# A change to a kernel

A Trainium2 kernel in raw Bass. Each change is traced through the code before it is run; then its result is given, and at the end why.

## The inputs

From the reference program:

~~~python
kernel_name = 'mk_xattn_ffn_d1_seqx_r2_a49de9'
~~~

The reference program's inputs, by name, type and shape:

~~~text
x: float32 [2, 2048, 512]
ctx_768: float32 [2, 77, 384]
L0_xattn_Wq: float32 [512, 512]
L0_xattn_Wk: float32 [384, 512]
L0_xattn_Wv: float32 [384, 512]
L0_xattn_Wo: float32 [512, 512]
L0_xattn_bo: float32 [512]
L0_ffn_gate_w: float32 [8, 512]
L0_ffn_w1: float32 [8, 512, 2048]
L0_ffn_w2: float32 [8, 2048, 512]
~~~

## The kernel

This version passes the check below. Parts that the changes do not touch are left out, as marked.

~~~python
import concourse.bass as bass
from concourse import mybir
from concourse.alu_op_type import AluOpType as ALU
from contextlib import ExitStack
F32 = mybir.dt.float32
F32R = mybir.dt.float32r
BF16 = mybir.dt.bfloat16
U32 = mybir.dt.uint32
ACT = mybir.ActivationFunctionType
AX = mybir.AxisListType
P = 128
B, S, D = 2, 2048, 512
H, HD = 8, 64
J, CK = 77, 384
E, F = 8, 2048
CAP = 2 * S // E
KD, KC, KF = D // P, CK // P, F // P
HJ = H * J
HALF = HJ // 2
MAIN, REST = 6 * J, 2 * J
PAIR = 2 * J
CH = [(c * P, min(P, HJ - c * P)) for c in range(-(-HJ // P))]
NCH = len(CH)
WC = NCH * P
TPB = 2
NT = S // P
NBLK = B * NT // TPB
COLS = B * E
CT = CAP // P
EPS = 1e-5
CAND = 3
ROUNDS = 15
NV = 5
def xattn_expert_choice(nc, x, ctx, wq, wk, wv, wo, bo, gate_w, w1, w2, out):
    xn2_rows = nc.dram_tensor("xn2_rows", (B * S, D), F32, kind="Internal").ap()
# ... lines 36 to 40 left out
    with top:
        def sb(scope, name, shape, dt=F32):
            return scope.enter_context(nc.sbuf_tensor(name, shape, dt))
        def sem(name):
            return top.enter_context(nc.semaphore(name))
# ... lines 46 to 60 left out
        XB = sb(top, "XB", [P, 2, TPB, D])
        XN = sb(top, "XN", [P, TPB, D])
# ... lines 63 to 71 left out
        ps = top.enter_context(nc.psum_tensor("ps", [P, 8, 512], F32))
# ... lines 73 to 99 left out
        G, GF = 4, KF // 4
# ... lines 101 to 105 left out
        AH = sb(attn, "AH", [P, B, KD, HJ], F32R)
        AL = sb(attn, "AL", [P, B, KD, HJ], F32R)
        BH = sb(attn, "BH", [P, B, NCH, D], F32R)
        BL = sb(attn, "BL", [P, B, NCH, D], F32R)
# ... lines 110 to 123 left out
        CONSTS = 9
# ... lines 125 to 136 left out
        def fold_bufs(n):
            kind, b, c = folds[n]
            pair = ps[:, 2 * (n % 4):2 * (n % 4) + 2, :]
            if kind == "A":
                src = pair[:, :, 0:HALF]
                hi, lo = (t[:, b, c, :].rearrange("p (h j) -> p h j", h=2) for t in (AH, AL))
            else:
                src = pair[:, 0, :]
                hi, lo = BH[:, b, c, :], BL[:, b, c, :]
            return src, hi, lo
        d_x = [sem(f"d_x{i}") for i in range(2)]
        d_xr = [sem(f"d_xr{i}") for i in range(2)]
        d_x1 = [sem(f"d_x1{i}") for i in range(2)]
        d_xn2 = [sem(f"d_xn2{i}") for i in range(2)]
        (v_st1, v_mv1, g_ve1, g_rs1, g_nb1, a_xn, p_xT, a_xTh, v_xTl, p_s, v_max, v_nmax, a_exp, v_rec, g_prob,
         p_pT, a_tails, v_tails, a_pTh, v_pTl, p_o, g_xr, v_x1, v_st2, v_mv2, g_ve2, g_rs2, g_nb2, a_xn2, p_xn2T,
         a_xn2T, p_g, v_gmax, v_gsub, a_gexp, v_gsum, v_grec, v_gate) = (sem(n) for n in (
             "v_st1 v_mv1 g_ve1 g_rs1 g_nb1 a_xn p_xT a_xTh v_xTl p_s v_max v_nmax a_exp v_rec g_prob "
             "p_pT a_tails v_tails a_pTh v_pTl p_o g_xr v_x1 v_st2 v_mv2 g_ve2 g_rs2 g_nb2 a_xn2 p_xn2T a_xn2T p_g "
             "v_gmax v_gsub a_gexp v_gsum v_grec v_gate").split())
        def sp_setup(sp):
            sp.dma_start(ctx_sb[:], ctx.rearrange("b j c -> j b c")).then_inc(d_ctx, 16)
# ... lines 159 to 191 left out
        def pe_setup(pe):
# ... lines 193 to 228 left out
            for n, (kind, b, c) in enumerate(folds):
# ... lines 230 to 236 left out
                else:
                    lo, hi = c * P, (c + 1) * P
                    ts = [t for t in range(KD) if t * PAIR < hi and (t + 1) * PAIR > lo]
                    for t in ts:
                        last = nc.tensor.matmul(ps[:, 2 * (n % 4), :], vx[:, b, t, lo:hi], wo_sb[:, t, :],
                                                start=(t == ts[0]), stop=(t == ts[-1]))
                last.then_inc(p_fold, 1)
        def act_setup(act):
            act_normalise(act, XB[:, 0], rs1, nb1, XN, g_nb1, a_xn, 0)
            act_xTh(act, 0)
            for n in range(len(folds)):
                act.wait_ge(p_fold, n + 1)
                src, hi, _ = fold_bufs(n)
                nc.scalar.activation(hi, src, ACT.Copy).then_inc(e_hi, 1)
        def dve_setup(dve):
# ... lines 252 to 262 left out
            for m, (dst, step, bank) in enumerate(((kx, 0, 2), (vx, PAIR, 4))):
# ... lines 264 to 266 left out
                for t in range(KD):
                    for h in range(2):
                        at = step * t + h * J
                        last = nc.vector.tensor_copy(
                            dst[h * HD:(h + 1) * HD, :, t, at:at + J],
                            ps[h * HD:(h + 1) * HD, bank + t // 2,
                               (t % 2) * B * J:(t % 2 + 1) * B * J].rearrange("p (b j) -> p b j", b=B))
# ... lines 274 to 286 left out
        XR = sb(tiles, "XR", [P, 2, TPB, D])
        PR = sb(tiles, "PR", [P, TPB, H, J])
        pTh = sb(tiles, "pTh", [P, TPB, NCH, P], F32R)
        pTl = sb(tiles, "pTl", [P, TPB, NCH, P], F32R)
        X1 = sb(tiles, "X1", [P, 2, TPB, D])
        XN2 = sb(tiles, "XN2", [P, 2, TPB, D])
        xn2T = sb(tiles, "xn2T", [P, TPB, D])
        st2 = sb(tiles, "st2", [P, TPB, 6])
        mv2 = sb(tiles, "mv2", [P, TPB, 2])
        rs2 = sb(tiles, "rs2", [P, TPB])
        ve2 = sb(tiles, "ve2", [P, TPB])
        nb2 = sb(tiles, "nb2", [P, TPB])
        nmax = sb(tiles, "nmax", [P, TPB, H])
        smax = sb(tiles, "smax", [P, TPB, H])
# ... lines 301 to 307 left out
        FIRST, LAST = -1, NBLK
        LOOP = (4, NBLK // B + 2)
        def steps(eng, body):
            for i in range(FIRST, LOOP[0]):
                body(i, i % 2, i // 2, lambda n: 0 <= n < NBLK)
            with eng.Fori(LOOP[0] // 2, LOOP[1] // 2, 1) as k:
                for u in range(2):
                    body(2 * k + u, u, k, lambda n: True)
            for i in range(LOOP[1], LAST + 1):
                body(i, i % 2, i // 2, lambda n: 0 <= n < NBLK)
        def transposed(i, has):
            return has(i + 1) and not at(i, -1)
        def tile_scores(t):
            return ps[:, 2 * t:2 * t + 2, 0:HALF].rearrange("p s (h j) -> p s h j", j=J)
        TAIL = CH[-1][1]
        tails = ps[0:TAIL, 1:3, HALF:HALF + P]
        gate_sc = ps[:, 3, HALF:HALF + TPB * E].rearrange("p (t e) -> p t e", e=E)
        gate_sc7 = ps[:, 7, 0:TPB * E].rearrange("p (t e) -> p t e", e=E)
        (s_init, s_bits, s_cand, s_hit, s_cnt, s_tot, s_kept, s_best, s_thr, s_link, s_mask, s_before, s_placed, s_vals, h_hot,
         h_used, h_found, h_fsum, h_idx) = (sem(n) for n in (
             "s_init s_bits s_cand s_hit s_cnt s_tot s_kept s_best s_thr s_link s_mask s_before s_placed s_vals h_hot "
             "h_used h_found h_fsum h_idx").split())
        SLOTS = 3
        GATED = NBLK // B + 2
        CHOICE = GATED + ROUNDS // SLOTS
        def at(i, n):
            return isinstance(i, int) and i == n
        def round_at(i, slot):
            if not isinstance(i, int):
                return None
            k = (i - GATED) * SLOTS + slot - (SLOTS - 1)
            return k if 0 <= k < ROUNDS else None
        def choice(bank):
            inside, sums = ps[:, bank, 128:128 + E * NT], ps[:, bank, 256:256 + E * NT]
            return inside, sums, ps[:, bank, 384:384 + E * CAND], ps[:, bank, 416:416 + NV * CT]
        BANK = (0, 7)
        def round_bank(b, k):
            return BANK[1] if b == 1 else 0 if k % SLOTS == 0 else 3
        chained = [0]
        def link(ins):
            chained[0] += 1
            ins.then_inc(s_link, 1)
            nc.vector.wait_ge(s_link, chained[0])
        def u32(t):
            return t[:].bitcast(U32)
        def spread(t):
            return t[:].unsqueeze(2).broadcast_to([P, E, NT])
        def each_cand(t):
            return t.unsqueeze(2).broadcast_to([P, E, CAND])
        def dve_narrow(dve, b, k):
            n = b * ROUNDS + k + 1
            counts = choice(round_bank(b, k))[2].rearrange("p (e m) -> p e m", m=CAND)
            dve.wait_ge(s_tot, n)
            nc.vector.scalar_tensor_tensor(out=kept[:], in0=counts, scalar=float(CAP), in1=cand[:],
                                           op0=ALU.is_ge, op1=ALU.mult).then_inc(s_kept, 1)
            dve.wait_ge(s_kept, n)
            nc.vector.tensor_reduce(best[:], kept[:], AX.X, ALU.max).then_inc(s_best, 1)
            dve.wait_ge(s_best, n)
            nc.vector.tensor_tensor(thr[:], thr[:], best[:], ALU.max).then_inc(s_thr, 1)
        def dve_round(dve, b, k):
            n = b * ROUNDS + k + 1
            if k == 0:
                dve.wait_ge(v_gate, (b + 1) * (NBLK // B))
                if b == 0:
                    nc.vector.memset(chain[:], 1.0)
                    link(nc.vector.memset(hit[:, 0, 0, 0:1], 0.0))
                    nc.vector.memset(chain[:, :, 0:1], 0.0)
                for m in range(CAND):
                    nc.vector.memset(bits[:, :, m:m + 1], 2.0 ** (32 * m - 95))
                nc.vector.memset(thr[:], 0.0).then_inc(s_init, 1)
                dve.wait_ge(s_init, b + 1)
            else:
                dve_narrow(dve, b, k - 1)
                dve.wait_ge(s_thr, n - 1)
                dve.wait_ge(s_bits, n - 1)
            nc.vector.tensor_tensor(u32(cand), each_cand(u32(thr)), u32(bits), ALU.bitwise_or).then_inc(s_cand, 1)
            dve.wait_ge(s_cand, n)
            shape = [P, E, CAND, NT]
            nc.vector.tensor_tensor(hit[:], probs[:, b].unsqueeze(2).broadcast_to(shape),
                                    cand[:].unsqueeze(3).broadcast_to(shape), ALU.is_ge).then_inc(s_hit, 1)
            nc.vector.tensor_scalar(u32(bits), u32(bits), 2, None, ALU.logical_shift_right).then_inc(s_bits, 1)
            dve.wait_ge(s_hit, n)
            with nc.allow_low_precision(reason="counts up to 16 are exact in bfloat16"):
                nc.vector.tensor_reduce(cnt[:], hit[:].rearrange("p e m t -> p (e m) t"), AX.X,
                                        ALU.add).then_inc(s_cnt, 1)
        def pe_round(pe, b, k):
            pe.wait_ge(s_cnt, b * ROUNDS + k + 1)
            nc.tensor.matmul(choice(round_bank(b, k))[2], ones_bf[:], cnt[:], start=True, stop=True).then_inc(s_tot, 1)
        def dve_masks(dve, b):
            dve_narrow(dve, b, ROUNDS - 1)
            dve.wait_ge(s_thr, (b + 1) * ROUNDS)
            nc.vector.tensor_tensor(tied[:], probs[:, b], spread(thr), ALU.is_equal)
            link(nc.vector.tensor_tensor(above[:], probs[:, b], spread(thr), ALU.is_gt))
            with nc.allow_low_precision(reason="counts up to 16 are exact in bfloat16"):
                nc.vector.tensor_reduce(cnt[:, 0:E], above[:], AX.X, ALU.add).then_inc(s_mask, 1)
        def pe_before(pe, b, m):
            pe.wait_ge(s_mask, 2 * b + m + 1)
            inside, sums, counts, _ = choice(BANK[b])
            if m == 0:
                nc.tensor.matmul(counts[:, 0:E], ones_bf[:], cnt[:, 0:E], start=True, stop=True)
            flat = (tied, chosen)[m][:].rearrange("p c t -> p (c t)")
            nc.tensor.matmul(inside, before_bf[:], flat, start=True, stop=True)
            nc.tensor.matmul(sums, ones_bf[:], flat, start=True, stop=True).then_inc(s_before, 1)
        def dve_places(dve, b, m):
            dve.wait_ge(s_before, 2 * b + m + 1)
            inside, sums, _, _ = choice(BANK[b])
            link(nc.vector.tensor_tensor_scan(run[:].rearrange("p c t -> p (c t)"),
                                              chain[:].rearrange("p c t -> p (c t)"), sums, 0.0, ALU.mult, ALU.add))
            link(nc.vector.tensor_tensor(run2[:], run[:], sums.rearrange("p (c t) -> p c t", t=NT), ALU.subtract))
            nc.vector.tensor_tensor(place[:], run2[:], inside.rearrange("p (c t) -> p c t", t=NT),
                                    ALU.add).then_inc(s_placed, 1)
            dve.wait_ge(s_placed, 2 * b + m + 1)
        def dve_chosen(dve, b):
            dve.wait_ge(s_before, 2 * b + 1)
            nc.vector.tensor_scalar(room[:], choice(BANK[b])[2][:, 0:E], -1.0, float(CAP), ALU.mult, ALU.add)
            dve_places(dve, b, 0)
            link(nc.vector.tensor_tensor(q1[:], place[:], spread(room), ALU.is_lt))
            link(nc.vector.tensor_tensor(q2[:], q1[:], tied[:], ALU.mult))
            nc.vector.tensor_tensor(chosen[:], q2[:], above[:], ALU.add).then_inc(s_mask, 1)
        def dve_gate_parts(b):
            prob = probs[:, b]
            link(nc.vector.tensor_copy(gp[0][:], prob))
            link(nc.vector.tensor_tensor(rest1[:], prob, gp[0][:], ALU.subtract))
            link(nc.vector.tensor_copy(gp[1][:], rest1[:]))
            link(nc.vector.tensor_tensor(rest2[:], rest1[:], gp[1][:], ALU.subtract))
            link(nc.vector.tensor_copy(gp[2][:], rest2[:]))
        def dve_rows(dve, b):
            link(nc.vector.tensor_scalar(q1[:], place[:], float(P), None, ALU.is_ge))
            link(nc.vector.scalar_tensor_tensor(out=q2[:], in0=place[:], scalar=float(2 * P), in1=q1[:],
                                                op0=ALU.is_ge, op1=ALU.add))
            link(nc.vector.scalar_tensor_tensor(out=quarter[:], in0=place[:], scalar=float(3 * P), in1=q2[:],
                                                op0=ALU.is_ge, op1=ALU.add))
            link(nc.vector.scalar_tensor_tensor(out=q1[:], in0=quarter[:], scalar=float(-P), in1=place[:],
                                                op0=ALU.mult, op1=ALU.add))
            link(nc.vector.scalar_tensor_tensor(out=q2[:], in0=q1[:], scalar=1.0, in1=chosen[:],
                                                op0=ALU.add, op1=ALU.mult))
            link(nc.vector.tensor_scalar(row[:, b], q2[:], -1.0, None, ALU.add))
        def dve_vals(b, e0, e1):
            n0, n1 = e0 * NT, e1 * NT
            shape = [P, n1 - n0, CT]
            def each(t):
                return t.unsqueeze(2).broadcast_to(shape)
            quarters = inq[:].rearrange("p c t q -> p (c t) q")[:, n0:n1, :]
            link(nc.vector.tensor_tensor(quarters, each(quarter[:].rearrange("p c t -> p (c t)")[:, n0:n1]),
                                         quarter_iota[:].unsqueeze(1).broadcast_to(shape), ALU.is_equal))
            numbers = [part_iota[:].broadcast_to([P, n1 - n0]), tile_iota[:, b].rearrange("p e t -> p (e t)")[:, n0:n1],
                       *(g[:].rearrange("p c t -> p (c t)")[:, n0:n1] for g in gp)]
            for v, number in enumerate(numbers):
                last = nc.vector.tensor_tensor(vals[:, b, e0:e1, :, v, :].rearrange("p c t q -> p (c t) q"),
                                               quarters, each(number), ALU.mult)
            last.then_inc(s_vals, 1)
# ... lines 459 to 462 left out
        def dve_one_hot(c):
            shape = [P, NT, P]
            nc.vector.tensor_tensor(hot[:], rows_flat[:, bass.ds(c * NT, NT)].unsqueeze(2).broadcast_to(shape),
                                    col_iota[:].unsqueeze(1).broadcast_to(shape), ALU.is_equal).then_inc(h_hot, 1)
        def pe_lookup(pe, c, bank):
            pe.wait_ge(h_hot, c + 1)
            for t in range(NT):
                last = nc.tensor.matmul(choice(bank)[3], hot[:, t, :],
                                        vals_flat[:, bass.ds(c * (NT * NV * CT) + t * NV * CT, NV * CT)],
                                        start=(t == 0), stop=(t == NT - 1))
            last.then_inc(h_used, 1)
        def dve_found(dve, c, bank):
            dve.wait_ge(h_used, c + 1)
            nc.vector.tensor_copy(found[:].rearrange("p v q -> p (v q)"), choice(bank)[3]).then_inc(h_found, 1)
            dve.wait_ge(h_found, c + 1)
            nc.vector.tensor_tensor(fsum[:], found[:, 2, :], found[:, 3, :], ALU.add).then_inc(h_fsum, 1)
            nc.vector.scalar_tensor_tensor(out=flat_idx[:, bass.ds(c * CT, CT)], in0=found[:, 1, :], scalar=float(P),
                                           in1=found[:, 0, :], op0=ALU.mult, op1=ALU.add)
            dve.wait_ge(h_fsum, c + 1)
            nc.vector.tensor_tensor(flat_gate[:, bass.ds(c * CT, CT)], fsum[:], found[:, 4, :],
                                    ALU.add).then_inc(h_idx, 1)
# ... lines 484 to 494 left out
        def passed(eng, sem, value):
            eng.wait_ge(sem, value)
            eng.sem_inc(f_passed, 1)
        def sp_weights(sp, i, e, g, wait):
            a, b = w1_g[e, :, :, g * GF * P:(g + 1) * GF * P], w2_g[e, :, g * GF:(g + 1) * GF, :]
            if wait:
                passed(sp, f_w2l, i * KF + (g - 1) * GF)
            sp.dma_start(w1_raw[:, g % 2], a).then_inc(f_raw[g % 2], 16)
            sp.dma_start(w2_raw[:, g % 2], b).then_inc(f_raw[g % 2], 16)
        def sp_attention(sp):
            def step(i, u, half, has):
# ... lines 506 to 512 left out
                for kind, n in lanes:
# ... lines 514 to 525 left out
                    else:
                        to1, to2, done = out_blk[n], xn2_blk[n], sp.snap(n + 1)
                        sp.wait_ge(v_x1, done)
                        sp.dma_start(to1, X1[:, u]).then_inc(d_x1[u], 16)
                        sp.wait_ge(a_xn2, done)
                        sp.dma_start(to2, XN2[:, u]).then_inc(d_xn2[u], 16)
            def has_(has, n):
                return has(n) if isinstance(n, int) else True
            def early(i, n, k):
                return n >= k if isinstance(n, int) else True
# ... lines 536 to 548 left out
        def pool_rstd(pool, mv, ve, rs, nb, ready, mid, scaled, done, used, n):
            pool.wait_ge(ready, n + 1)
            if not isinstance(n, int) or n > 0:
                pool.wait_ge(used, n)
            pool.tensor_tensor(nb[:], mv[:, :, 0], minus_c[:], ALU.mult)
            pool.tensor_tensor(ve[:], mv[:, :, 1], eps_c[:], ALU.add).then_inc(mid, 1)
            pool.wait_ge(mid, n + 1)
            pool.tensor_tensor(rs[:], ve[:], pow_c[:], ALU.pow).then_inc(scaled, 1)
            pool.wait_ge(scaled, n + 1)
            pool.tensor_tensor(nb[:], nb[:], rs[:], ALU.mult).then_inc(done, 1)
        def pool_gather(pool, i, first):
            if not first:
                passed(pool, f_rows, i * CT * 16)
            pool.wait_ge(h_idx, i + 1)
            pool.tensor_copy(gidx[:], flat_idx[:, bass.ds(i * CT, CT)]).then_inc(f_gidx, 1)
            passed(pool, f_gidx, i + 1)
            if first:
                pool.wait_ge(a_xn, NBLK)
                for u in range(2):
                    pool.wait_ge(d_xn2[u], 16 * NBLK // B // 2)
            else:
                passed(pool, f_tr, i * KD)
# ... lines 571 to 575 left out
        def pool_attention(pool):
            def step(i, u, half, has):
                if has(i - 1):
                    if at(i, 1):
                        pool.wait_ge(d_bo, 16 * TPB)
                    pool.wait_ge(d_xr[1 - u], 16 * half + 16 * u)
                    pool.tensor_tensor(XR[:, 1 - u], XR[:, 1 - u], bo_rows[:], ALU.add).then_inc(g_xr, 1)
                if at(i, NBLK):
                    pool_gather(pool, 0, True)
                if has(i - 2):
                    pool_rstd(pool, mv2, ve2, rs2, nb2, v_mv2, g_ve2, g_rs2, g_nb2, a_xn2, i - 2)
                if has(i + 2):
                    pool_rstd(pool, mv1, ve1, rs1, nb1, v_mv1, g_ve1, g_rs1, g_nb1, a_xn, i + 2)
# ... lines 589 to 594 left out
        def act_gate_exp(act, n):
            act.wait_ge(v_gsub, n + 1)
            nc.scalar.activation(gexp[:], gsub[:], ACT.Exp).then_inc(a_gexp, 1)
        def act_xn2T(act, n):
            act.wait_ge(p_xn2T, n + 1)
            nc.scalar.activation(xn2T[:], ps[:, 6:8, :], ACT.Copy).then_inc(a_xn2T, 1)
        def act_normalise(act, src, rs, nb, dst, ready, done, n):
            act.wait_ge(ready, n + 1)
            for t in range(TPB):
                last = nc.scalar.activation(dst[:, t, :], src[:, t, :], ACT.Identity, bias=nb[:, t:t + 1],
                                            scale=rs[:, t:t + 1])
            last.then_inc(done, 1)
        def act_xTh(act, n):
            act.wait_ge(p_xT, n + 1)
            nc.scalar.activation(xTh[:], ps[:, 6:8, :], ACT.Copy).then_inc(a_xTh, 1)
        def act_attention(act):
            def exp(i, t):
                act.wait_ge(v_nmax, 2 * i + t + 1)
                for h in range(H):
                    last = nc.scalar.activation(PR[:, t, h, :], tile_scores(t)[:, h // 4, h % 4, :], ACT.Exp,
                                                bias=nmax[:, t, h:h + 1], scale=HD ** -0.5,
                                                accum_out=ssum[:, t * H + h:t * H + h + 1])
                last.then_inc(a_exp, 1)
            def step(i, u, half, has):
                if has(i - 1):
                    act.wait_ge(p_pT, i)
                    nc.scalar.activation(pTh[0:TAIL, :, NCH - 1, :], tails, ACT.Copy).then_inc(a_tails, 1)
                    nc.scalar.activation(pTh[:, :, 0:NCH - 1, :],
                                         ps[:, 6:8, :].rearrange("p t (c q) -> p t c q", q=P),
                                         ACT.Copy).then_inc(a_pTh, 1)
                if has(i - 3):
                    act_gate_exp(act, i - 3)
                if has(i):
                    exp(i, 0)
                if transposed(i, has):
                    act_xTh(act, i + 1)
                if has(i - 2):
                    if not isinstance(i, int) or i >= 4:
                        act.wait_ge(d_xn2[u], 16 * half - 16)
                    act_normalise(act, X1[:, u], rs2, nb2, XN2[:, u], g_nb2, a_xn2, i - 2)
                if has(i):
                    exp(i, 1)
                if has(i + 2):
                    act_normalise(act, XB[:, u], rs1, nb1, XN, g_nb1, a_xn, i + 2)
                if has(i - 2):
                    act_xn2T(act, i - 2)
            steps(act, step)
        def stats(src, st, done):
            for t in range(TPB):
                last = nc.vector.bn_stats(st[:, t, :], src[:, t, :])
            last.then_inc(done, 1)
        def aggregate(st, mv, done):
            for t in range(TPB):
                last = nc.vector.bn_aggr(mv[:, t, :], st[:, t, :])
            last.then_inc(done, 1)
        def dve_gate_scores(dve, n, scores):
            dve.wait_ge(p_g, n + 1)
            nc.vector.tensor_reduce(gmax[:], scores, AX.X, ALU.max).then_inc(v_gmax, 1)
            dve.wait_ge(v_gmax, n + 1)
            nc.vector.tensor_tensor(gsub[:], scores, gmax[:].unsqueeze(2).broadcast_to([P, TPB, E]),
                                    ALU.subtract).then_inc(v_gsub, 1)
        def dve_gate(dve, n):
            dve.wait_ge(a_gexp, n + 1)
            nc.vector.tensor_reduce(gsum[:], gexp[:], AX.X, ALU.add).then_inc(v_gsum, 1)
            dve.wait_ge(v_gsum, n + 1)
            nc.vector.reciprocal(grec[:], gsum[:]).then_inc(v_grec, 1)
            dve.wait_ge(v_grec, n + 1)
            b, pair = n // (NBLK // B), n % (NBLK // B) if isinstance(n, int) else n & (NBLK // B - 1)
            flat = probs[:].rearrange("p b e t -> p (b e t)")
            for t in range(TPB):
                to = b * (E * NT) + pair * TPB + t
                last = nc.vector.tensor_scalar(flat[:, bass.ds(to, E, step=NT)], gexp[:, t, :],
                                               grec[:, t:t + 1], None, ALU.mult)
            last.then_inc(v_gate, 1)
        def dve_x1(dve, n, u, stored):
            dve.wait_ge(p_o, n + 1)
            dve.wait_ge(g_xr, n + 1)
            if stored is not None:
                dve.wait_ge(d_x1[u], stored)
            nc.vector.tensor_tensor(X1[:, u], ps[:, 4:6, :], XR[:, u], ALU.add).then_inc(v_x1, 1)
        def dve_xTl(dve, n):
            dve.wait_ge(a_xTh, n + 1)
            nc.vector.tensor_tensor(xTl[:], ps[:, 6:8, :], xTh[:].bitcast(F32), ALU.subtract).then_inc(v_xTl, 1)
        def dve_attention(dve):
            def maximum(i, t):
                dve.wait_ge(p_s, 2 * i + t + 1)
                nc.vector.tensor_reduce(smax[:, t, :].rearrange("p (s h) -> p s h", s=2), tile_scores(t),
                                        AX.X, ALU.max).then_inc(v_max, 1)
                dve.wait_ge(v_max, 2 * i + t + 1)
                nc.vector.tensor_scalar(nmax[:, t, :], smax[:, t, :], -HD ** -0.5, None,
                                        ALU.mult).then_inc(v_nmax, 1)
            def step(i, u, half, has):
                if round_at(i, 0) is not None:
                    dve_round(dve, 0, round_at(i, 0))
                if at(i, CHOICE + 1):
                    dve_places(dve, 0, 1)
                    dve_rows(dve, 0)
                if has(i - 1):
# ... lines 693 to 697 left out
                    nc.vector.tensor_tensor(pTl[:, :, 0:NCH - 1, :],
                                            ps[:, 6:8, :].rearrange("p t (c q) -> p t c q", q=P),
                                            pTh[:, :, 0:NCH - 1, :].bitcast(F32), ALU.subtract).then_inc(v_pTl, 1)
                if round_at(i, 1) is not None:
                    dve_round(dve, 0, round_at(i, 1))
                if has(i - 3) and not at(i, CHOICE + 1):
                    dve_gate_scores(dve, i - 3, gate_sc)
                if has(i - 2):
                    dve_x1(dve, i - 2, u, 16 * half - 16 if not isinstance(i, int) or i >= 4 else None)
                if at(i, CHOICE + 1):
                    dve_vals(0, 0, 1)
                    dve_one_hot(0)
                    dve_found(dve, 0, BANK[0])
                    dve_gate_scores(dve, i - 3, gate_sc)
                if has(i):
                    maximum(i, 0)
                if has(i - 2):
                    dve.wait_ge(v_x1, i - 1)
                    stats(X1[:, u], st2, v_st2)
                if has(i + 2):
                    dve.wait_ge(d_x[u], 16 * half + 32)
# ... lines 719 to 727 left out
                if has(i + 2):
                    dve.wait_ge(v_st1, i + 3)
                if at(i, CHOICE):
                    dve.wait_ge(p_s, 2 * i + 2)
                    dve_masks(dve, 0)
# ... lines 733 to 736 left out
                if has(i - 3):
                    dve_gate(dve, i - 3)
                if transposed(i, has):
                    dve_xTl(dve, i + 1)
                if has(i):
                    for t in range(TPB):
                        dve.wait_ge(a_exp, 2 * i + t + 1)
                        nc.vector.reciprocal(srec[:, t * H:(t + 1) * H],
                                             ssum[:, t * H:(t + 1) * H]).then_inc(v_rec, 1)
                if round_at(i, 2) is not None:
                    dve_round(dve, 0, round_at(i, 2))
                if at(i, GATED + 1):
                    dve_gate_parts(0)
                if at(i, CHOICE):
                    dve_chosen(dve, 0)
            steps(dve, step)
            dve_x1(dve, NBLK - 1, (NBLK - 1) % 2, 16 * (NBLK // 2 - 1))
            dve.wait_ge(v_x1, NBLK)
            stats(X1[:, (NBLK - 1) % 2], st2, v_st2)
            dve.wait_ge(g_nb2, NBLK - 1)
            dve.wait_ge(v_st2, NBLK)
            aggregate(st2, mv2, v_mv2)
        def pe_xT():
            for t in range(TPB):
                for dk in range(KD):
                    last = nc.tensor.transpose(ps[:, 6 + t, dk * P:(dk + 1) * P],
                                               XN[:, t, dk * P:(dk + 1) * P], ident[:])
            last.then_inc(p_xT, 1)
        def pe_gate(scores):
            for t in range(TPB):
                for dk in range(KD):
                    last = nc.tensor.matmul(scores[:, t, :], xn2T[:, t, dk * P:(dk + 1) * P], gwT[:, dk, :],
                                            start=(dk == 0), stop=(dk == KD - 1))
            last.then_inc(p_g, 1)
        def pe_xn2T(u):
            for t in range(TPB):
                for dk in range(KD):
                    last = nc.tensor.transpose(ps[:, 6 + t, dk * P:(dk + 1) * P],
                                               XN2[:, u, t, dk * P:(dk + 1) * P], ident[:])
            last.then_inc(p_xn2T, 1)
        def pe_attention(pe):
            def three(psum, pairs, **kw):
                n = len(pairs)
                for k, (wh, wl, mh, ml) in enumerate(pairs):
                    nc.tensor.matmul(psum, wh, mh, start=(k == 0), stop=False, **kw)
                    nc.tensor.matmul(psum, wh, ml, start=False, stop=False, **kw)
                    last = nc.tensor.matmul(psum, wl, mh, start=False, stop=(k == n - 1), **kw)
                return last
            def second_norm(i, u, has):
                pe.wait_ge(a_xn2, i - 1)
                if has(i + 1):
                    pe.wait_ge(v_xTl, i + 2)
                pe_xn2T(u)
            def step(i, u, half, has):
                if round_at(i - 1, 2) is not None:
                    pe_round(pe, 0, round_at(i - 1, 2))
                if at(i, CHOICE + 1):
                    pe_before(pe, 0, 1)
                if has(i - 1):
                    pe.wait_ge(g_prob, 2 * i - 1)
                    if has(i - 3):
                        pe.wait_ge(a_xn2T, i - 2)
                    elif has(i):
                        pe.wait_ge(v_xTl, i + 1)
# ... lines 801 to 808 left out
                if has(i - 3):
                    pe.wait_ge(a_xn2T, i - 2)
                    pe_gate(gate_sc)
                if round_at(i, 0) is not None:
                    pe_round(pe, 0, round_at(i, 0))
                if at(i, 0):
                    pe.wait_ge(e_lo, len(folds))
                if has(i):
# ... lines 817 to 824 left out
                    for t in range(TPB):
                        for part in range(2):
                            if has(i - 1) and (t, part) == (0, 1):
                                pe.wait_ge(v_tails, i)
                            if has(i - 3) and (t, part) == (1, 1):
                                pe.wait_ge(v_gsub, i - 2)
                            if round_at(i, 1) is not None and (t, part) == (1, 1):
                                pe_round(pe, 0, round_at(i, 1))
                            last = three(ps[:, 2 * t + part, 0:HALF],
# ... lines 834 to 837 left out
                        last.then_inc(p_s, 1)
                if transposed(i, has):
                    pe.wait_ge(a_xn, i + 2)
                    if has(i - 1):
                        pe.wait_ge(v_pTl, i)
                    pe_xT()
                if has(i - 1):
                    pe.wait_ge(v_pTl, i)
                    if has(i - 2):
                        pe.wait_ge(v_x1, i - 1)
                    n = i - 1
                    if isinstance(n, int):
                        batch = n // (NBLK // B)
                        base = [(batch * NCH + c) * D for c in range(NCH)]
                    else:
                        base0 = pe.snap(n // (NBLK // B) * (NCH * D))
                        base = [base0 + c * D for c in range(NCH)]
                    fh, fl = (m[:].rearrange("p b k n -> p (b k n)") for m in (BH, BL))
                    for t in range(TPB):
                        last = three(ps[:, 4 + t, :],
                                     [(pTh[0:k, t, c, :], pTl[0:k, t, c, :],
                                       fh[0:k, bass.ds(base[c], D)], fl[0:k, bass.ds(base[c], D)])
                                      for c, (_, k) in enumerate(CH)])
                        if t == 0 and has(i - 2) and not at(i, NBLK):
                            second_norm(i, u, has)
                        if t == 0 and at(i, CHOICE):
                            pe.wait_ge(a_exp, 2 * i + 1)
                            pe_before(pe, 0, 0)
                        if t == 0 and at(i, CHOICE + 1):
                            pe.wait_ge(s_vals, 1)
                            pe_lookup(pe, 0, BANK[0])
                    last.then_inc(p_o, 1)
                elif has(i - 2):
                    second_norm(i, u, has)
                if at(i, CHOICE + 1):
                    second_norm(i, u, has)
            steps(pe, step)
        tiles.close()
        attn.close()
        ffn = ExitStack()
        SLOTS1, SLOTS2 = 4, 8
        w1h = sb(ffn, "w1h", [P, SLOTS1, KD, P], F32R)
        w1l = sb(ffn, "w1l", [P, SLOTS1, KD, P], F32R)
        w2h = sb(ffn, "w2h", [P, SLOTS2, D], F32R)
        w2l = sb(ffn, "w2l", [P, SLOTS2, D], F32R)
        eTh = sb(ffn, "eTh", [P, 2, KD, CAP], F32R)
        eTl = sb(ffn, "eTl", [P, 2, KD, CAP], F32R)
        hf = sb(ffn, "hf", [P, 2, CAP])
        hh = sb(ffn, "hh", [P, 4, CAP], F32R)
        hl = sb(ffn, "hl", [P, 4, CAP], F32R)
        Y = sb(ffn, "Y", [P, CT, D])
        flat_eTh = eTh[:].rearrange("p b k n -> p (b k n)")
        flat_eTl = eTl[:].rearrange("p b k n -> p (b k n)")
        EB = KD * CAP
        def columns(eng, body):
            body(0, True)
            body(1, True)
            with eng.Fori(2, COLS - 1, 1) as i:
                body(i, True)
            body(COLS - 1, False)
        ROUNDS_AT = range(2, 2 + ROUNDS)
        CHOICE_AT = ROUNDS_AT[-1] + 1
        LOOKUP = 3
        TURNS = tuple(range(KF // 2, KF, 2))
        def sp_experts(sp):
            for g in range(2, G):
                sp_weights(sp, 0, 0, g, True)
            with sp.Fori(1, COLS, 1) as i:
                for g in range(G):
                    sp_weights(sp, i, i & (E - 1), g, True)
        def pool_experts(pool):
            def body(i, more):
                if more:
                    pool_gather(pool, i + 1, False)
                pool.tensor_copy(sidx[:], flat_idx[:, bass.ds(i * CT, CT)]).then_inc(f_sidx, 1)
                passed(pool, f_sidx, i + 1)
                for c in range(CT):
                    if c < CT // 2:
                        passed(pool, f_yd, i * (CT // 2) + c + 1)
                    else:
                        passed(pool, f_ya, i * (CT // 2) + c - CT // 2 + 1)
                    pool.indirect_dma_start(out=out_rows,
                                            out_offset=bass.IndirectOffsetOnAxis(ap=sidx[:, c:c + 1], axis=0),
                                            in_=Y[:, c, :], in_offset=None, compute_op=ALU.add,
                                            ).then_inc(f_scat, 16)
                passed(pool, f_scat, (i + 1) * CT * 16)
                pool.sem_inc(f_yfree, 1)
            pool_rstd(pool, mv2, ve2, rs2, nb2, v_mv2, g_ve2, g_rs2, g_nb2, a_xn2, NBLK - 1)
            for u in range(2):
                pool.wait_ge(d_xn2[u], 16 * NBLK // 2)
                pool.wait_ge(d_x1[u], 16 * NBLK // 2)
            columns(pool, body)
        def act_experts(act):
            def weights(i, f, wait1, wait2):
                g, j = divmod(f, GF)
                if j == 0:
                    act.wait_ge(f_raw[g % 2], 64 * i + 32 * (g // 2 + 1))
                if wait1 is not None:
                    act.wait_ge(f_up, wait1)
                nc.scalar.activation(w1h[:, f % SLOTS1], w1_raw[:, g % 2, :, j * P:(j + 1) * P],
                                     ACT.Copy).then_inc(f_w1h, 1)
                if wait2 is not None:
                    act.wait_ge(f_down, wait2)
                nc.scalar.activation(w2h[:, f % SLOTS2], w2_raw[:, g % 2, j, :], ACT.Copy).then_inc(f_w2h, 1)
            def token_chunk(i, k, bank):
                act.wait_ge(f_tr, i * KD + k + 1)
                half = (i & 1) * EB
                nc.scalar.activation(flat_eTh[:, bass.ds(half + k * CAP, CAP)], ps[:, bank, :],
                                     ACT.Copy).then_inc(f_eTh, 1)
            def body(i, more):
                for f in range(KF):
                    if f + 2 < KF:
                        weights(i, f + 2, i * KF + f - 1 if f >= 2 else None,
                                i * KF + f - 5 if f >= 6 else None)
                    elif more:
                        weights(i + 1, f + 2 - KF, i * KF + f - 1, i * KF + f - 5)
                    act.wait_ge(f_up, i * KF + f + 1)
                    if f >= 2:
                        act.wait_ge(f_h, i * KF + f - 1)
                    nc.scalar.activation(hf[:, f % 2, :], ps[:, 4 + f % 2, :], ACT.Gelu).then_inc(f_gelu, 1)
                    if at(i, 0) and f == 0:
                        act_gate_exp(act, NBLK - 2)
                        act_xn2T(act, NBLK - 1)
                    if at(i, 0) and f == 2:
                        act_gate_exp(act, NBLK - 1)
                    if more and f - 1 in TURNS:
                        token_chunk(i + 1, TURNS.index(f - 1), 6)
                act.wait_ge(f_yfree, i + 1)
                for c in range(CT // 2, CT):
                    if c < CT - 1:
                        act.wait_ge(f_out, i * (CT - 1) + c + 1)
                    else:
                        act.wait_ge(f_down, (i + 1) * KF)
                    nc.scalar.activation(Y[:, c, :], ps[:, c, :], ACT.Copy,
                                         scale=flat_gate[:, bass.ds(i * CT + c, 1)]).then_inc(f_ya, 1)
            act.wait_ge(p_o, NBLK)
            for f in range(2):
                weights(0, f, None, None)
            for k in range(KD):
                token_chunk(0, k, k)
            u = (NBLK - 1) % 2
            act.wait_ge(d_xn2[u], 16 * (NBLK // 2 - 1))
            act_normalise(act, X1[:, u], rs2, nb2, XN2[:, u], g_nb2, a_xn2, NBLK - 1)
            columns(act, body)
        def dve_experts(dve):
            def weights(f, n):
                g, j = divmod(f, GF)
                dve.wait_ge(f_w1h, n + 1)
                nc.vector.tensor_tensor(w1l[:, f % SLOTS1], w1_raw[:, g % 2, :, j * P:(j + 1) * P],
                                        w1h[:, f % SLOTS1].bitcast(F32), ALU.subtract).then_inc(f_w1l, 1)
                dve.wait_ge(f_w2h, n + 1)
                nc.vector.tensor_tensor(w2l[:, f % SLOTS2], w2_raw[:, g % 2, j, :],
                                        w2h[:, f % SLOTS2].bitcast(F32), ALU.subtract).then_inc(f_w2l, 1)
            def token_chunk(i, k, bank):
                dve.wait_ge(f_eTh, i * KD + k + 1)
                at = bass.ds((i & 1) * EB + k * CAP, CAP)
                nc.vector.tensor_tensor(flat_eTl[:, at], ps[:, bank, :], flat_eTh[:, at].bitcast(F32),
                                        ALU.subtract).then_inc(f_eTl, 1)
            def body(i, more):
                for f in range(KF):
                    if f + 2 < KF or more:
                        weights((f + 2) % KF, i * KF + f + 2)
                    dve.wait_ge(f_gelu, i * KF + f + 1)
                    if f >= 4:
                        dve.wait_ge(f_down, i * KF + f - 3)
                    nc.vector.tensor_copy(hh[:, f % 4], hf[:, f % 2, :]).then_inc(f_hh, 1)
                    dve.wait_ge(f_hh, i * KF + f + 1)
                    nc.vector.tensor_tensor(hl[:, f % 4], hf[:, f % 2, :], hh[:, f % 4].bitcast(F32),
                                            ALU.subtract).then_inc(f_h, 1)
                    if more and f == LOOKUP - 2:
                        dve_one_hot(i + 1)
                    if more and f == LOOKUP:
                        dve_found(dve, i + 1, BANK[1])
                    if at(i, 0) and f == 0:
                        dve_gate(dve, NBLK - 2)
                        dve_vals(0, 1, E)
                    if at(i, 0) and f == 1:
                        dve_gate_scores(dve, NBLK - 1, gate_sc7)
                    if at(i, 0) and f == 2:
                        dve_gate(dve, NBLK - 1)
                    q = i * KF + f if isinstance(i, int) else None
                    if q in ROUNDS_AT:
                        dve_round(dve, 1, q - ROUNDS_AT[0])
                    if q == CHOICE_AT:
                        dve_masks(dve, 1)
                    if q == CHOICE_AT + 2:
                        dve_chosen(dve, 1)
                    if q == CHOICE_AT + 4:
                        dve_places(dve, 1, 1)
                        dve_rows(dve, 1)
                    if q == CHOICE_AT + 5:
                        dve_gate_parts(1)
                    if q == CHOICE_AT + 6:
                        dve_vals(1, 0, E)
                    if more and f - 1 in TURNS:
                        token_chunk(i + 1, TURNS.index(f - 1), 6)
                dve.wait_ge(f_yfree, i + 1)
                for c in range(CT // 2):
                    dve.wait_ge(f_out, i * (CT - 1) + c + 1)
                    nc.vector.tensor_scalar(Y[:, c, :], ps[:, c, :], flat_gate[:, bass.ds(i * CT + c, 1)],
                                            None, ALU.mult).then_inc(f_yd, 1)
            dve.sem_inc(f_yfree, 1)
            for f in range(2):
                weights(f, f)
            for k in range(KD):
                token_chunk(0, k, k)
            dve_gate_scores(dve, NBLK - 2, gate_sc7)
            columns(dve, body)
        def pe_experts(pe):
            def transposes(i, k, bank):
                if k == 0:
                    pe.wait_ge(f_rows, 16 * CT * (i + 1))
                if bank == 6:
                    pe.wait_ge(f_eTl, i * KD + k)
                for c in range(CT):
                    last = nc.tensor.transpose(ps[:, bank, c * P:(c + 1) * P],
                                               rows_in[:, c, k * P:(k + 1) * P], ident[:])
                last.then_inc(f_tr, 1)
            def up(i, f):
                pe.wait_ge(f_w1l, i * KF + f + 1)
                if f == 0:
                    pe.wait_ge(f_eTl, (i + 1) * KD)
                if at(i, 0) and f == 0:
                    pe.wait_ge(v_x1, NBLK)
                if f >= 2:
                    pe.wait_ge(f_gelu, i * KF + f - 1)
                for k in range(KD):
                    chunk = bass.ds(halves[0] + k * CAP, CAP)
                    wh, wl = w1h[:, f % SLOTS1, k, :], w1l[:, f % SLOTS1, k, :]
                    nc.tensor.matmul(ps[:, 4 + f % 2, :], wh, flat_eTh[:, chunk], start=(k == 0), stop=False)
                    nc.tensor.matmul(ps[:, 4 + f % 2, :], wh, flat_eTl[:, chunk], start=False, stop=False)
                    last = nc.tensor.matmul(ps[:, 4 + f % 2, :], wl, flat_eTh[:, chunk], start=False,
                                            stop=(k == KD - 1))
                last.then_inc(f_up, 1)
            def down(i, f):
                pe.wait_ge(f_h, i * KF + f + 1)
                pe.wait_ge(f_w2l, i * KF + f + 1)
                for c in range(CT):
                    th, tl = (t[:, f % 4, c * P:(c + 1) * P] for t in (hh, hl))
                    wh, wl = w2h[:, f % SLOTS2, :], w2l[:, f % SLOTS2, :]
                    nc.tensor.matmul(ps[:, c, :], th, wh, start=(f == 0), stop=False)
                    nc.tensor.matmul(ps[:, c, :], th, wl, start=False, stop=False)
                    last = nc.tensor.matmul(ps[:, c, :], tl, wh, start=False, stop=(f == KF - 1))
                    if f == KF - 1 and c < CT - 1:
                        last.then_inc(f_out, 1)
                last.then_inc(f_down, 1)
            halves = [0]
            def body(i, more):
                halves[0] = (i & 1) * EB if isinstance(i, int) else pe.snap((i & 1) * EB)
                for f in range(KF):
                    up(i, f)
                    q = i * KF + f if isinstance(i, int) else None
                    if at(i, 0) and f == 0:
                        pe.wait_ge(a_xn2, NBLK)
                        pe.wait_ge(v_gsub, NBLK - 1)
                        pe_xn2T((NBLK - 1) % 2)
                    if at(i, 0) and f == 1:
                        pe.wait_ge(a_xn2T, NBLK)
                        pe_gate(gate_sc7)
                    if q is not None and q - 1 in ROUNDS_AT:
                        pe_round(pe, 1, q - 1 - ROUNDS_AT[0])
                    if more and f == LOOKUP:
                        pe_lookup(pe, i + 1, BANK[1])
                    if q == CHOICE_AT + 1:
                        pe_before(pe, 1, 0)
                    if q == CHOICE_AT + 3:
                        pe_before(pe, 1, 1)
                    if f >= 2:
                        down(i, f - 2)
                    if more and f in TURNS:
                        transposes(i + 1, TURNS.index(f), 6)
                for f in range(KF - 2, KF):
                    down(i, f)
            pe.wait_ge(v_gsub, NBLK - 2)
            for k in range(KD):
                transposes(0, k, k)
            pe.wait_ge(a_xn2T, NBLK - 1)
            pe_gate(gate_sc7)
            columns(pe, body)
        with nc.Block() as block:
            @block.sync
            def _(sp):
                sp_setup(sp)
                sp_attention(sp)
                sp_experts(sp)
            @block.gpsimd
            def _(pool):
                pool_setup(pool)
                pool_attention(pool)
                pool_experts(pool)
            @block.scalar
            def _(act):
                act_setup(act)
                act_attention(act)
                act_experts(act)
            @block.vector
            def _(dve):
                dve_setup(dve)
                dve_attention(dve)
                dve_experts(dve)
            @block.tensor
            def _(pe):
                pe_setup(pe)
                pe_attention(pe)
                pe_experts(pe)
        ffn.close()
_INS = ['x', 'ctx_768', 'L0_xattn_Wq', 'L0_xattn_Wk', 'L0_xattn_Wv', 'L0_xattn_Wo', 'L0_xattn_bo', 'L0_ffn_gate_w',
        'L0_ffn_w1', 'L0_ffn_w2']
def kernel(**inputs):
    import numpy as _np
    import concourse.bacc as _bacc
    from concourse import mybir as _mybir
# ... lines 1150 to 1152 left out
    for name in _INS:
        a = _np.ascontiguousarray(inputs[name])
        arrays[f"in_{name}_dram"] = a
        args.append(nc.dram_tensor(f"in_{name}_dram", a.shape, _mybir.dt.from_np(a.dtype), kind="ExternalInput").ap())
    out = nc.dram_tensor("out_dram", (B, S, D), _mybir.dt.float32, kind="ExternalOutput").ap()
# ... lines 1158 to 1161 left out
~~~

## The check

Each version is built for the chip and then run in the instruction-level simulator with its race detector on. The run must end, and the outputs must be finite and agree with the reference within bounds. A version can fail by a data race, a semaphore race, a deadlock, NaN or inf, wrong values, a read of memory that it has not written, or a refusal by the build. The simulator fills memory that was never written with NaN and refuses most reads of bytes that still belong to an earlier tile.

## Change 1, to the kernel above

~~~diff
--- before.py
+++ after.py
@@ -636,7 +636,7 @@
                     exp(i, 1)
                 if has(i + 2):
                     act_normalise(act, XB[:, u], rs1, nb1, XN, g_nb1, a_xn, i + 2)
-                if has(i - 2):
+                if has(i - 2) and not at(i, NBLK):
                     act_xn2T(act, i - 2)
             steps(act, step)
         def stats(src, st, done):
@@ -869,8 +869,6 @@
                     last.then_inc(p_o, 1)
                 elif has(i - 2):
                     second_norm(i, u, has)
-                if at(i, CHOICE + 1):
-                    second_norm(i, u, has)
             steps(pe, step)
         tiles.close()
         attn.close()
@@ -895,7 +893,7 @@
             with eng.Fori(2, COLS - 1, 1) as i:
                 body(i, True)
             body(COLS - 1, False)
-        ROUNDS_AT = range(2, 2 + ROUNDS)
+        ROUNDS_AT = range(3, 3 + ROUNDS)
         CHOICE_AT = ROUNDS_AT[-1] + 1
         LOOKUP = 3
         TURNS = tuple(range(KF // 2, KF, 2))
@@ -956,9 +954,13 @@
                         act.wait_ge(f_h, i * KF + f - 1)
                     nc.scalar.activation(hf[:, f % 2, :], ps[:, 4 + f % 2, :], ACT.Gelu).then_inc(f_gelu, 1)
                     if at(i, 0) and f == 0:
+                        u = (NBLK - 1) % 2
+                        act.wait_ge(d_xn2[u], 16 * (NBLK // 2 - 1))
+                        act_normalise(act, X1[:, u], rs2, nb2, XN2[:, u], g_nb2, a_xn2, NBLK - 1)
+                    if at(i, 0) and f == 1:
                         act_gate_exp(act, NBLK - 2)
                         act_xn2T(act, NBLK - 1)
-                    if at(i, 0) and f == 2:
+                    if at(i, 0) and f == 3:
                         act_gate_exp(act, NBLK - 1)
                     if more and f - 1 in TURNS:
                         token_chunk(i + 1, TURNS.index(f - 1), 6)
@@ -975,9 +977,7 @@
                 weights(0, f, None, None)
             for k in range(KD):
                 token_chunk(0, k, k)
-            u = (NBLK - 1) % 2
-            act.wait_ge(d_xn2[u], 16 * (NBLK // 2 - 1))
-            act_normalise(act, X1[:, u], rs2, nb2, XN2[:, u], g_nb2, a_xn2, NBLK - 1)
+            act_xn2T(act, NBLK - 2)
             columns(act, body)
         def dve_experts(dve):
             def weights(f, n):
@@ -1009,25 +1009,27 @@
                     if more and f == LOOKUP:
                         dve_found(dve, i + 1, BANK[1])
                     if at(i, 0) and f == 0:
-                        dve_gate(dve, NBLK - 2)
+                        dve_gate_scores(dve, NBLK - 2, gate_sc7)
                         dve_vals(0, 1, E)
                     if at(i, 0) and f == 1:
+                        dve_gate(dve, NBLK - 2)
+                    if at(i, 0) and f == 2:
                         dve_gate_scores(dve, NBLK - 1, gate_sc7)
-                    if at(i, 0) and f == 2:
+                    if at(i, 0) and f == 3:
                         dve_gate(dve, NBLK - 1)
                     q = i * KF + f if isinstance(i, int) else None
                     if q in ROUNDS_AT:
                         dve_round(dve, 1, q - ROUNDS_AT[0])
                     if q == CHOICE_AT:
                         dve_masks(dve, 1)
-                    if q == CHOICE_AT + 2:
+                    if q == CHOICE_AT + 3:
                         dve_chosen(dve, 1)
-                    if q == CHOICE_AT + 4:
+                    if q == CHOICE_AT + 5:
                         dve_places(dve, 1, 1)
                         dve_rows(dve, 1)
-                    if q == CHOICE_AT + 5:
+                    if q == CHOICE_AT + 7:
                         dve_gate_parts(1)
-                    if q == CHOICE_AT + 6:
+                    if q == CHOICE_AT + 8:
                         dve_vals(1, 0, E)
                     if more and f - 1 in TURNS:
                         token_chunk(i + 1, TURNS.index(f - 1), 6)
@@ -1041,7 +1043,6 @@
                 weights(f, f)
             for k in range(KD):
                 token_chunk(0, k, k)
-            dve_gate_scores(dve, NBLK - 2, gate_sc7)
             columns(dve, body)
         def pe_experts(pe):
             def transposes(i, k, bank):
@@ -1087,20 +1088,22 @@
                 for f in range(KF):
                     up(i, f)
                     q = i * KF + f if isinstance(i, int) else None
-                    if at(i, 0) and f == 0:
+                    if at(i, 0) and f in (0, 2):
+                        pe.wait_ge(a_xn2T, NBLK - 1 + f // 2)
+                        pe_gate(gate_sc7)
+                    if at(i, 0) and f == 1:
                         pe.wait_ge(a_xn2, NBLK)
                         pe.wait_ge(v_gsub, NBLK - 1)
                         pe_xn2T((NBLK - 1) % 2)
-                    if at(i, 0) and f == 1:
-                        pe.wait_ge(a_xn2T, NBLK)
-                        pe_gate(gate_sc7)
                     if q is not None and q - 1 in ROUNDS_AT:
                         pe_round(pe, 1, q - 1 - ROUNDS_AT[0])
+                    if at(i, 0) and f == LOOKUP:
+                        pe.wait_ge(v_gsub, NBLK)
                     if more and f == LOOKUP:
                         pe_lookup(pe, i + 1, BANK[1])
-                    if q == CHOICE_AT + 1:
+                    if q == CHOICE_AT + 2:
                         pe_before(pe, 1, 0)
-                    if q == CHOICE_AT + 3:
+                    if q == CHOICE_AT + 4:
                         pe_before(pe, 1, 1)
                     if f >= 2:
                         down(i, f - 2)
@@ -1111,8 +1114,8 @@
             pe.wait_ge(v_gsub, NBLK - 2)
             for k in range(KD):
                 transposes(0, k, k)
-            pe.wait_ge(a_xn2T, NBLK - 1)
-            pe_gate(gate_sc7)
+            pe.wait_ge(a_xn2, NBLK - 1)
+            pe_xn2T((NBLK - 2) % 2)
             columns(pe, body)
         with nc.Block() as block:
             @block.sync
~~~

### Trace

1. The hunks, in diff order.
 - ACT attention: `act_xn2T` is skipped at i = 16 (banks 6, 7; `p_xn2T`, `a_xn2T`).
 - PE attention: the `second_norm` at `CHOICE + 1` = 16 is removed (`a_xn2` wait, XN2[:,0], banks 6, 7).
 - `ROUNDS_AT` moves from 2..16 to 3..17, so `CHOICE_AT` goes from 17 to 18.
 - ACT experts: normalise(15) moves into column 0 at f = 0; gate_exp(14) and xn2T(15) to f = 1; gate_exp(15) to f = 3; xn2T(14) is placed before `columns`.
 - DVE experts: scores(14) at f = 0, gate(14) at f = 1, scores(15) at f = 2, gate(15) at f = 3. The choice steps become chosen +3 (q = 21), places/rows +5 (23), gate parts +7 (25), vals +8 (26). scores(14) before `columns` is removed.
 - PE experts: gates at f = 0 and 2, xn2T(15) at f = 1, a new wait `v_gsub` 16 at f = 3, `pe_before` at q = 20 and 22, xn2T(14) before `columns`.

2. Constants: NT = 16, NBLK = 16, KF = 16, KD = 4, CT = 4, GATED = 10, CHOICE = 15. `body(0)` and `body(1)` run with integer i, so q covers 0..31.

3. Is the moved xn2T(14) safe? PE leaves attention after the output matmuls, having waited `v_pTl` 16, so banks 6 and 7 are drained of pT. It then waits `v_gsub` 14, does `transposes(0, k, k)` in banks 0 to 3, waits `a_xn2` 15 and transposes XN2[:,0], taking `p_xn2T` to 15. ACT has normalise(14) at i = 16, then `p_o` 16, weights, token chunks, then `act_xn2T(act, NBLK - 2)` with wait 15. The gate(13) read of xn2T precedes the transposes on PE, and the TensorE skill page states that matmuls complete in program order. This closes.

4. Does column 0 deadlock? PE f = 0: up, `a_xn2T` 15, gate(14), `p_g` 15. DVE f = 0: `f_gelu` 1, scores(14), `v_gsub` 15. ACT f = 0: gelu, then normalise(15) after `d_xn2[1]` 112 and `g_nb2` 16, giving `a_xn2` 16. PE f = 1: up, `a_xn2` 16, `v_gsub` 15, xn2T(15). ACT f = 1: gelu, gate_exp(14), xn2T(15), `a_xn2T` 16. DVE f = 1: one-hot(1), gate(14) on `a_gexp` 15. PE f = 2: up, gate(15), `p_g` 16. DVE f = 2: scores(15), `v_gsub` 16. Every awaited count comes from an instruction that does not depend on its waiter.

5. Column 0, f = 3. PE waits `v_gsub` 16 before `pe_lookup(1, 7)`, so the bank 7 read of `gate_sc7` is finished. DVE does found(1), gate(15), then round 0 of batch 1, whose `v_gate` wait is (1 + 1) * 8 = 16, just supplied. PE at q = 4 waits `s_cnt` 16, issued after found(1). No overlap in bank 7 here.

6. Is late reuse of X1 by ffn buffers a danger? X1[:,1] is now read at column 0, f = 0. Left-out allocations prevent exact addresses. The ffn total is 110592 B and the four shown attn buffers take 80384 B, so XR, PR, pTh and pTl (23360 B) put X1 at 103744 at the earliest, where only Y (102400 to 110592) could lie. Y is written after `f_out` or `f_down` of the last f, long after PE's `a_xn2` 16 wait. Closed.

7. Gate scratch: gsub for 15 is rewritten after DVE waited `a_gexp` 15 in gate(14); gexp for 15 is written after `v_gsub` 16, which follows gate(14). xn2T(15) is written after `p_xn2T` 16, behind gate(14) on PE. These close.

8. Middle and last rounds. DVE round k is at q = 3 + k, PE round k at q = 4 + k. Last: DVE k = 14 at q = 17, PE k = 14 at q = 18 (i = 1, f = 2). `dve_masks` is at DVE q = 18; its `dve_narrow` waits `s_tot` 30 and reads counts in bank 7, columns 384:408.

9. Question: what keeps the lookup of column 2 off that read? At q = 19, i = 1 and f = 3 = LOOKUP, so PE runs `pe_lookup(pe, 2, BANK[1])`, writing bank 7, columns 416:436. Before it PE has met `s_cnt` 30 (DVE q = 17), `f_h` 17 and `f_w2l` 17 in down(1, 0), `f_w1l` 20 (DVE weights(19), start of q = 17), `f_gelu` 18 (ACT q = 17) and `h_hot` 3. That one-hot runs on DVE at f = 1, q = 17. The new `v_gsub` wait is under `at(i, 0)`. None of these requires the q = 18 narrow. Previously `pe_before(1, 0)` was at q = 18, waiting `s_mask` 3 from the masks at q = 17, ahead of the lookup; now it stands at q = 20, behind it. So a TensorE write and a VectorE read of bank 7 are unordered.

10. The reverse side: `pe_before(1, 0)` at q = 20 writes bank 7, columns 128:392. Its wait `s_mask` 3 comes from DVE q = 18. DVE reads the lookup result in `dve_found(2)` at q = 19, after the masks. PE before q = 20 has also met `f_h` 18 (DVE q = 17), `f_w1l` 21 (DVE q = 18, start) and `f_gelu` 19. None follows found(2), whose `h_found` is awaited only by DVE. Formerly the next `pe_before` after the lookup waited `s_mask` 4, from `dve_chosen` at q = 19 after found. Now a second unordered pair exists in bank 7.

11. Do the disjoint columns excuse this? The PSUM page of the Trainium skill says that a TensorE write and a VectorE read in one bank and quadrant collide even at disjoint columns, and that guarding must be by bank. All 128 partitions are involved in both pairs.

12. The rest: `pe_before(1, 1)` at q = 22 waits `s_mask` 4 from chosen at q = 21; places at q = 23 waits `s_before` 4; vals at q = 26 precedes column 8. These are ordered.

13. Weighing: no hang, no unwritten read and no wrong count was found. Two pairs in bank 7 have no ordering: the lookup write at q = 19 against the narrow read at q = 18, met first, and the `pe_before` write at q = 20 against found(2). The missing order holds on every schedule, though actual overlap depends on timing. The forecast is a race report for a PSUM bank conflict in column 1.

Verdict before the run: it fails with a data race (chance of passing: 14 in 100).

### Result

The version failed with a data race.

~~~text
PsumBankConflict: PSUM bank conflict (core 0): PE WRITE(ps) and the earlier DVE READ(ps) both use PSUM bank 7, partitions 0-31, and nothing orders them: the earlier instruction is DVE instruction #781 and engine PE is only synchronized with DVE instructions through #776.
Prior Instruction I-3246 : DVE TensorScalarPtr wait:S[s_tot]>=30 out=[dt.float32@kept_set:[[24, 128], [1, 24]]] in=[dt.float32@ps_set+3968:[[4096, 128], [1, 24]], 512, dt.float32@cand_set:[[24, 128], [1, 24]]] op0=AluOpType.is_ge reverse0=False op1=AluOpType.mult reverse1=False apply_transpose=False is_tensor_scalar_addr=False is_scalar_tensor_tensor=True is_tensor_tensor_scan=False negate_second_output=False  update:S[s_kept]++1
Current Instruction I-6341 :  PE Matmult wait:S[h_hot]>=3 out=[dt.float32@ps_set+4000:[[4096, 128], [1, 20]]] in=[dt.bfloat16@vals_set+640:[[5120, 128], [1, 20]], dt.bfloat16@hot_set:[[2048, 128], [1, 128]]] start_tensor_calc=True stop_tensor_calc=False tile_size=(128, 128) tile_position=(0, 0) 
~~~

## Trying a fix

Step 9 found this pair: DVE #781, I-3246 with `s_tot` 30, is the q = 18 narrow; PE's I-6341 with `h_hot` 3 is `pe_lookup(2)`, known only through #776. The lookup needs `s_mask` 3. Step 10's unreported pair needs `h_found` 3 before `pe_before(1, 0)`.

~~~diff
--- before.py
+++ after.py
@@ -1100,7 +1100,10 @@
                     if at(i, 0) and f == LOOKUP:
                         pe.wait_ge(v_gsub, NBLK)
+                    if q == CHOICE_AT + 1:
+                        pe.wait_ge(s_mask, 3)
                     if more and f == LOOKUP:
                         pe_lookup(pe, i + 1, BANK[1])
                     if q == CHOICE_AT + 2:
+                        pe.wait_ge(h_found, 3)
                         pe_before(pe, 1, 0)
                     if q == CHOICE_AT + 4:
~~~

`s_mask` 3 follows the narrow read, and `h_found` 3 follows the copy of lookup 2, so both bank 7 pairs become ordered. The new risk is deadlock: the masks need `s_tot` 30 and `f_gelu` 19, both supplied by PE work up to q = 18; found(2) needs `h_used` 3 and `f_gelu` 20, supplied by q = 19. No count or allocation changes. A fault hidden behind the first, perhaps in left-out lines, is the remaining doubt. Chance of passing: 88 in 100.

The patched version passed the check.

The run confirms that both waits let the version end without a race or deadlock in the simulator; the patched version was not run on a chip. The two waits were not tested apart, so `h_found` 3 rests on the code. The patch cures the fault and keeps the change, but the lookup of column 2 no longer overlaps the batch 1 masks. A wait for `s_kept` 30 at the same place would guard the narrow read more tightly.

## Why change 1 failed

The rule is the one on the PSUM page of the Trainium skill: a TensorE write that overlaps a VectorE read in one bank and quadrant raises `PSUM_COLLISION`, even at disjoint columns, and such reads mostly return wrong data. Before the change, the `s_mask` 3 wait inside `pe_before(pe, 1, 0)` came ahead of the lookup on PE and ordered it behind the narrow. A chip is exposed whenever the two overlap; not run.

The trace in hindsight. The forecast of a bank 7 race in column 1 was right. Step 9 decided it, by naming both instructions and the protection that had moved behind the lookup.

Step 10's second pair was not reported, but it is real in the code: the `s_mask` 3 wait does not cover `dve_found(2)`. In the patched version `h_found` 3 orders it.

Step 6 rests on left-out allocations for the address of X1. The pass with that move unchanged supports its conclusion in the simulator only.

To carry over. When steps sharing a PSUM bank move to other trips, replay the trip where another user of that bank runs, and check that the wait which used to precede it has not moved behind it. Disjoint columns of the bank do not excuse a missing order.
